# A change to a kernel

A Trainium2 kernel in raw Bass. Each change is traced through the code before it is run; then its result is given, and at the end why.

## The inputs

From the reference program:

~~~python
kernel_name = 'mk_perceiver_d1_seqx_r4_23d271'
~~~

The reference program's inputs, by name, type and shape:

~~~text
x: float32 [1, 128, 256]
ctx_1024: float32 [1, 12544, 256]
L0_xattn_Wq: float32 [256, 512]
L0_xattn_bq: float32 [512]
L0_xattn_Wk: float32 [256, 512]
L0_xattn_bk: float32 [512]
L0_xattn_Wv: float32 [256, 256]
L0_xattn_bv: float32 [256]
L0_xattn_Wo: float32 [256, 256]
L0_xattn_bo: float32 [256]
L0_xattn_pos_bias: float32 [1, 16, 1, 1]
L0_attn_W_in: float32 [256, 1024]
L0_attn_conv_w: float32 [512, 1, 4]
L0_attn_W_x: float32 [512, 32]
L0_attn_W_dt: float32 [16, 512]
L0_attn_b_dt: float32 [512]
L0_attn_W_Bp: float32 [16, 512]
L0_attn_D_param: float32 [512]
L0_attn_W_out: float32 [512, 256]
L0_ffn_k0: bool [512, 1024]
L0_ffn_k1: bool [1024, 1024]
L0_ffn_k2: bool [1024, 256]
L0_ffn_s0: float32 []
L0_ffn_s1: float32 []
L0_ffn_s2: float32 []
~~~

## The kernel

This version passes the check below. Parts that the changes do not touch are left out, as marked.

~~~python
import math
from contextlib import ExitStack
import concourse.bass as bass
from concourse import mybir
FP32 = mybir.dt.float32
BF16 = mybir.dt.bfloat16
F32R = mybir.dt.float32r
U8 = mybir.dt.uint8
I32 = mybir.dt.int32
ACT = mybir.ActivationFunctionType
ALU = mybir.AluOpType
AX = mybir.AxisListType
P = 128
D = 256
DK = D // P
H = 16
R = 32
DH = D // H
VW = DH + 1
TOPK = 32
S_LEN = 12544
TC = 7
TW = TC * P
HW = TW // 2
NT = S_LEN // TW
SUB = HW // 2
NSUB = TW // SUB
G = H * R // P
NPART = 3
RP = R * NPART
TURN_G = 2
KRING = 7
QUAD = 32
NQ = P // QUAD
DI = 512
DS = 16
CI = DI // P
TAPS = 4
F1 = 1024
NEG = -3.0e38
EPS = 1e-5
LINKS = 11
FLAG_T = 10
def perceiver_block(nc, a, out):
    ctx = ExitStack()
    with ctx:
        def sb(name, shape, dt=FP32):
            return ctx.enter_context(nc.sbuf_tensor(name, shape, dt))
        def pb(name, shape):
            return ctx.enter_context(nc.psum_tensor(name, shape, FP32))
        def sem(name):
            return ctx.enter_context(nc.semaphore(name))
        key_rows = nc.dram_tensor("key_rows", (H * RP, S_LEN), BF16, kind="Internal").ap()
        key_parts = key_rows.rearrange("(n s) c -> n s c", s=NPART)
        qry_rows = nc.dram_tensor("qry_rows", (H * RP, 2, P), BF16, kind="Internal").ap()
        qry_again = nc.dram_tensor("qry_again", (H * R, 2, P), BF16, kind="Internal").ap()
        qry_parts = qry_rows.rearrange("(g p s) b q -> p g s b q", g=G, s=NPART)
        qry_fourth = qry_again.rearrange("(g p) b q -> p g b q", g=G)
        value_rows = nc.dram_tensor("value_rows", (H, P, S_LEN // P * VW), FP32, kind="Internal").ap()
        def sb_below(name, shape, dt):
            with nc.sbuf_tensor(name, shape, dt) as tensor:
                return tensor
        ctx_split = sb_below("ctx_split", [P, 2, 2, DK, TW], F32R)
        scores2 = sb("scores", [P, 2, NT * TW])
        wkv_split = sb_below("wkv_split", [P, 2, DK * (G * P + D)], F32R)
        vhead = sb("vhead", [P, 2, S_LEN // P, VW])
        outT = sb("outT", [P, H + 1, P])
        select = sb("select", [P, VW])
        kring = sb("kring", [P, KRING * TW], BF16)
        probs = sb("probs", [P, 2, TW])
        pt = sb("pt", [P, 2, TW])
# ... lines 72 to 89 left out
        thr = sb("thr", [P, 2])
# ... lines 91 to 103 left out
        at = [2 * 2 * DK * TW]
        def view(base, lo, n):
            return base[:, lo:lo + n]
        def place(n):
            v = view(sflat, at[0], n)
            at[0] += n
            return v
        half = TW // 2
        ctx_sb = [place(TC * D).rearrange("p (c d) -> p c d", c=TC) for _ in range(2)]
        ctxT_hi, ctxT_lo = [[ctx_split[:, j, i] for i in range(2)] for j in range(2)]
        rest = [place(TW) for _ in range(2)]
        part1, part2, part3 = [[place(half).bitcast(BF16) for _ in range(G)] for _ in range(3)]
        vtile = [place(H * TC * VW).rearrange("p (h c w) -> p h c w", h=H, c=TC) for _ in range(2)]
        wkv = probs[:, :, :].rearrange("p a n -> p (a n)")[:, 0:DK * (G * P + D)]
        wk = wkv[:, 0:DK * G * P].rearrange("p (k n) -> p k n", k=DK)
        wv = wkv[:, DK * G * P:].rearrange("p (k n) -> p k n", k=DK)
        wkv_hi, wkv_lo = [wkv_split[:, j] for j in range(2)]
        wk_hi, wk_lo = [w[:, 0:DK * G * P].rearrange("p (k n) -> p k n", k=DK) for w in (wkv_hi, wkv_lo)]
        wv_hi, wv_lo = [w[:, DK * G * P:].rearrange("p (k n) -> p k n", k=DK) for w in (wkv_hi, wkv_lo)]
        wq = place(DK * G * P).rearrange("p (k n) -> p k n", k=DK)
        bv_bc = place(D)
        qf, qrest = place(G * P), place(G * P)
        qpart = [place(G * P // 2).bitcast(BF16) for _ in range(3)]
# ... lines 127 to 132 left out
        def room(n):
            v = view(sflat, NT * TW + vt[0], n)
            vt[0] += n
            return v
# ... lines 137 to 143 left out
        z_sb, conv, conv2, u, e1, e2, dt, sp, absd, keep, hs, y, bp, ub, sz = [c4() for _ in range(15)]
        xp = room(2 * P).rearrange("p (b n) -> p b n", b=2)
        FT = F1 // P
# ... lines 147 to 166 left out
        psO = pb("psO", [P, 512])
        psM = pb("psM", [P, 512])
        psH = (psO, psM)
# ... lines 170 to 175 left out
        s_wq = sem("query_weights_in")
# ... lines 177 to 179 left out
        s_one = sem("ones_ready")
# ... lines 181 to 184 left out
        s_xt = sem("xn_transposed")
        s_xc = sem("xnT_ready")
        s_qm = sem("q_projected")
        s_qp = sem("q_parts_ready")
        s_qw = sem("q_rows_written")
        s_qs = sem("q_stack_loaded")
        s_tp = sem("ctx_transposed")
# ... lines 192 to 198 left out
        s_kw = [sem(f"key_rows_written{g}") for g in range(G)]
        s_vm = sem("values_projected")
        s_v = sem("values_ready")
        s_kin = [sem(f"key_tile_in{i}") for i in range(KRING)]
        s_mm = sem("scores_in_psum")
        s_cp = sem("scores_in_sbuf")
        s_exp = sem("exp_ready")
        s_msk = sem("masked_ready")
        s_t1 = sem("probs_transposed")
        s_e0 = sem("pt_ready")
        s_pv = sem("weighted_sum_added")
        s_vw = [sem(f"values_written{i}") for i in range(2)]
        s_vin = [sem(f"values_in{i}") for i in range(2)]
# ... lines 212 to 223 left out
        T = {n: sem(n) for n in (
# ... lines 225 to 231 left out
        KW = 16 * NPART
        SMALL = 11
        def flat(v):
            return v.rearrange("p c n -> p (c n)")
        def scalar_tail(act):
            def wait(n):
                act.wait_ge(T[n], 1)
            def f(dst, src, func, done, **kw):
                nc.scalar.activation(dst, src, func, **kw).then_inc(T[done], 1)
# ... lines 241 to 261 left out
            def turn_rows(src, ready, done):
                pe.wait_ge(*ready)
                for k in range(DK):
                    last = nc.tensor.transpose(psM[:, k * P:(k + 1) * P], src[:, k * P:(k + 1) * P], ident[:, :])
                last.then_inc(T[done], 1)
# ... lines 267 to 304 left out
            def layer(w, rows, parts, ps, done):
                for ft in range(F1 // P):
                    for k in range(rows):
                        for i in range(3):
                            last = nc.tensor.matmul(ps[:, ft // 4, (ft % 4) * P:(ft % 4 + 1) * P],
                                                    w[:, k, ft * P:(ft + 1) * P], parts[i][:, k * P:(k + 1) * P],
                                                    start=(k == 0 and i == 0), stop=(k == rows - 1 and i == 2))
                last.then_inc(T[done], 1)
# ... lines 313 to 324 left out
        def vector_tail(dve):
            cnt = [0]
            def link(ins):
                cnt[0] += 1
                ins.then_inc(s_dv, 1)
                dve.wait_ge(s_dv, cnt[0])
            def each(make):
                for c in range(CI):
                    cnt[0] += 1
                    make(c).then_inc(s_dv, 1)
                dve.wait_ge(s_dv, cnt[0])
            V = nc.vector
            def norm(src, dst, var, std, ready):
                link(V.bn_stats(stats[:, :], src))
                link(V.bn_aggr(mv[:, :], stats[:, :]))
                V.tensor_scalar(mv[:, 1:2], mv[:, 1:2], EPS, None, ALU.add).then_inc(T[var], 1)
                dve.wait_ge(T[std], 1)
                link(V.reciprocal(rstd[:, 1:2], rstd[:, 0:1]))
                V.tensor_scalar(dst, src, mv[:, 0:1], rstd[:, 1:2], ALU.subtract, ALU.mult).then_inc(T[ready], 1)
# ... lines 344 to 399 left out
            def parts(src, n, dst, r):
                link(V.tensor_copy(dst[0][:, 0:n], src))
                link(V.tensor_tensor(out=r, in0=src, in1=dst[0][:, 0:n], op=ALU.subtract))
                link(V.tensor_copy(dst[1][:, 0:n], r))
                link(V.tensor_tensor(out=dst[2][:, 0:n], in0=r, in1=dst[1][:, 0:n], op=ALU.subtract))
# ... lines 405 to 420 left out
        def _(sp):
            def load_ctx(t, i):
                src = a["ctx_1024"][0][bass.ds(t * TW, TW), :] if not isinstance(t, int) \
                    else a["ctx_1024"][0][t * TW:(t + 1) * TW, :]
                sp.dma_start(ctx_sb[i], src.rearrange("(c p) d -> p c d", p=P)).then_inc(s_ctx[i], 16)
            def weights(dst, name, done):
                sp.dma_start(dst, a[name].rearrange("(k p) n -> p k n", p=P)).then_inc(done, 16)
# ... lines 428 to 433 left out
            def key_writes(t):
                for g in range(G):
                    u = G * t + g
                    cols = bass.ds(t * TW, TW)
                    rows = slice(g * P, (g + 1) * P)
                    sp.wait_ge(s_k1, u + 1)
                    sp.dma_start(key_parts[rows, 0, cols], part1[g]).then_inc(s_kw[g], 16)
                    sp.wait_ge(s_k2, u + 1)
                    sp.dma_start(key_parts[rows, 1, cols], part2[g]).then_inc(s_kw[g], 16)
                    sp.wait_ge(s_k3, u + 1)
                    sp.dma_start(key_parts[rows, 2, cols], part3[g]).then_inc(s_kw[g], 16)
            def value_writes(t, i):
                sp.wait_ge(s_v, TC * (t + 1))
                sp.dma_start(value_rows[:, :, bass.ds(t * TC * VW, TC * VW)].rearrange("h p n -> p h n"),
                             vtile[i].rearrange("p h c w -> p h (c w)")).then_inc(s_vw[i], 16)
            for t in range(2):
                sp.wait_ge(s_tp, 2 * (t + 1))
                load_ctx(t + 2, t)
                key_writes(t)
                value_writes(t, t)
            sp.wait_ge(s_qp, 2)
            q1, q2, q3, q0 = [v.rearrange("p (g q) -> p g q", g=G) for v in (qpart + [qzero])]
            for s, b, src in ((0, 0, q1), (1, 0, q1), (2, 0, q1), (0, 1, q3), (1, 1, q2), (2, 1, q2)):
# ... lines 457 to 467 left out
            sp.dma_start(qstack[RP:P, :, :, :], qry_again.rearrange("(h p) b q -> p h b q", p=R)).then_inc(s_qs, 16)
            def stream(h, t):
                cols = slice(t * TW, (t + 1) * TW)
                slot = slice((t % KRING) * TW, (t % KRING + 1) * TW)
                sp.dma_start(kring[0:RP, slot], key_rows[bass.ds(h * RP, RP), cols]).then_inc(s_kin[t % KRING], 16)
                sp.dma_start(kring[RP:P, slot], key_parts[bass.ds(h * R, R), 0, cols]).then_inc(s_kin[t % KRING], 16)
            sp.wait_ge(s_kw[0], KW * (NT - 2))
            for t in range(KRING):
                stream(0, t)
            for t in range(NT - 2, NT):
                key_writes(t)
                value_writes(t, t % 2)
            for g in range(G):
                sp.wait_ge(s_kw[g], KW * NT)
            for t in range(KRING, NT):
                sp.wait_ge(s_mm, t - KRING + 1)
                stream(0, t)
            with sp.Fori(1, H) as h:
                for t in range(NT):
                    sp.wait_ge(s_mm, h * NT + (t - KRING + 1))
                    stream(h, t)
            def bcast(dst, src, n):
                sp.dma_start(dst, src.rearrange("(o n) -> o n", o=1).broadcast_to([P, n])).then_inc(s_ld, 16)
            def cols(dst, src):
                sp.dma_start(dst, src.rearrange("(g p) -> p g", p=P), allow_slow_non_contiguous=True)\
                    .then_inc(s_ld, 16)
# ... lines 494 to 505 left out
            sp.dma_start(w_out, a["L0_attn_W_out"].rearrange("(k p) n -> p k n", p=P)).then_inc(s_w3, 16)
            sp.wait_ge(s_msk, (H - 2) * NT + W8T)
            for k, lo, rows, n in (("L0_ffn_k0", 0, K0R, F1), ("L0_ffn_k1", o1, K1R, F1), ("L0_ffn_k2", o2, K2R, D)):
                sp.dma_start(w8[:, lo:lo + rows * n].rearrange("p (k n) -> p k n", k=rows),
# ... lines 510 to 514 left out
        def _(pool):
            nc.gpsimd.memset(ident[:, :], 0.0).then_inc(s_id, 1)
            nc.gpsimd.memset(ones[:, :], 1.0).then_inc(s_one, 1)
            pool.wait_ge(s_id, 1)
            nc.gpsimd.affine_select(out=ident[:, :], in_=ident[:, :], compare_op=ALU.not_equal, fill=1.0, base=0,
                                    pattern=[[-1, P]], channel_multiplier=1).then_inc(s_id, 1)
            for i in range(2):
                nc.gpsimd.memset(vtile[i][:, :, :, DH:VW], 1.0).then_inc(s_one, 1)
            def third_part(t, g):
                pool.wait_ge(s_k2, G * t + g + 1)
                if not (isinstance(t, int) and t == 0):
                    pool.wait_ge(s_kw[g], KW * t)
                nc.gpsimd.tensor_tensor(out=part3[g], in0=rest[g % 2], in1=part2[g],
                                        op=ALU.subtract).then_inc(s_k3, 1)
# ... lines 529 to 533 left out
            for i in range(2):
                pool.wait_ge(s_vw[i], 16 * NT // 2)
            for i in range(2):
                pool.dma_start(vhead[:, i, :, :].rearrange("p c w -> p (c w)"), value_rows[i]).then_inc(s_vin[i], 16)
            with pool.Fori(0, (H - 2) // 2) as i:
                for j in range(2):
                    pool.wait_ge(s_pv, (2 * i + j + 1) * NT + 2)
                    pool.dma_start(vhead[:, j, :, :].rearrange("p c w -> p (c w)"),
                                   value_rows[bass.ds(2 * i + j + 2, 1)].rearrange("o p n -> (o p) n"))\
                        .then_inc(s_vin[j], 16)
            pool.wait_ge(s_w8, 48)
            pool.wait_ge(s_msk, (H - 1) * NT)
            for lo, n in ((0, o1), (o1, o2 - o1), (o2, K2R * D)):
                nc.gpsimd.tensor_scalar(wb[:, lo:lo + n], w8[:, lo:lo + n], 2.0, -1.0, ALU.mult,
                                        ALU.add).then_inc(s_wb, 1)
        @block.scalar
        def _(act):
            def bcast(dst, src, n, done):
                act.dma_start(dst, src.rearrange("(o n) -> o n", o=1).broadcast_to([P, n])).then_inc(done, 16)
            def cols(dst, src, done):
                act.dma_start(dst, src.rearrange("(g p) -> p g", p=P), allow_slow_non_contiguous=True)\
                    .then_inc(done, 16)
# ... lines 556 to 558 left out
            bcast(pos[:, :], a["L0_xattn_pos_bias"].rearrange("a h b c -> (a h b c)"), H, s_bq)
            def take_ctxT(t, i, k):
                act.wait_ge(s_tp, 2 * t + k + 1)
                if k == 0:
                    act.wait_ge(s_vm, TC * t)
                nc.scalar.activation(ctxT_hi[i][:, k, :], psTf[:, 0:TW], ACT.Copy).then_inc(s_ch, 1)
            def take_part1(t, g):
                u = G * t + g
                act.wait_ge(s_kp, u + 1)
                if not (isinstance(t, int) and t == 0):
                    act.wait_ge(s_kw[g], KW * t)
                nc.scalar.activation(part1[g].rearrange("p (a n) -> p a n", a=2), psA[g % 2][:, :, 0:HW],
                                     ACT.Identity, bias=bk[:, g:g + 1]).then_inc(s_k1, 1)
            def take_part2(t, g):
                act.wait_ge(s_r, G * t + g + 3)
                nc.scalar.activation(part2[g], rest[g % 2], ACT.Copy).then_inc(s_k2, 1)
            def key_tile(t, i, more):
                if more:
                    take_ctxT(t + 1, 1 - i, 0)
                for g in range(G):
                    if more and g == TURN_G:
                        take_ctxT(t + 1, 1 - i, 1)
                    take_part1(t, g)
                    if g > 0:
                        take_part2(t, g - 1)
                take_part2(t, G - 1)
            take_ctxT(0, 0, 0)
            take_ctxT(0, 0, 1)
            act.wait_ge(s_wload, 32)
            nc.scalar.activation(wkv_hi, wkv, ACT.Copy).then_inc(s_wh, 1)
            act.wait_ge(s_bkv, 32)
            key_tile(0, 0, True)
            act.wait_ge(s_sv, 1)
            nc.scalar.activation(rstd[:, 0:1], mv[:, 1:2], ACT.Sqrt).then_inc(s_sq, 1)
            key_tile(1, 1, True)
            act.wait_ge(s_xt, 1)
            nc.scalar.activation(xnT[:, :, :], psM[:, 0:D].rearrange("p (k n) -> p k n", k=DK),
                                 ACT.Copy).then_inc(s_xc, 1)
            with act.Fori(1, NT // 2 - 1) as i:
                for j in range(2):
                    key_tile(2 * i + j, j, True)
            key_tile(NT - 2, 0, True)
            key_tile(NT - 1, 1, False)
            def copy_scores(hA, par, t):
                n = hA * NT + t
                act.wait_ge(s_mm, n + 1)
                if not (isinstance(hA, int) and hA < 2):
                    act.wait_ge(s_msk, n - 2 * NT + 1)
                elif t == 0 and par == 0:
                    act.wait_ge(s_v, TC * NT)
                    act.wait_ge(s_k3, G * NT)
                elif t == 0:
                    for g in range(G):
                        act.wait_ge(s_kw[g], KW * NT)
                    for i in range(2):
                        act.wait_ge(s_vw[i], 8 * NT)
                nc.scalar.activation(scores2[:, par, t * TW:(t + 1) * TW].rearrange("p (a n) -> p a n", a=2),
                                     psA[t % 2][:, :, 0:HW], ACT.Copy).then_inc(s_cp, 1)
            def exps(hB, par, t):
                m = hB * NT + t
                if t == 0:
                    act.wait_ge(s_thr, hB + 1)
                act.wait_ge(s_t1, m + 1)
                nc.scalar.activation(probs[:, t % 2, :], scores2[:, par, t * TW:(t + 1) * TW], ACT.Exp,
                                     bias=nbias[:, par:par + 1]).then_inc(s_exp, 1)
            def take_pt(hB, t):
                m = hB * NT + t
                act.wait_ge(s_pv, m + 1)
                act.wait_ge(s_t1, m + 3)
                nc.scalar.activation(pt[:, t % 2, :], psTf[:, 0:TW], ACT.Copy).then_inc(s_e0, 1)
            def head(hB, hA, par, more=True):
                for t in range(NT):
                    if hB is not None and t + 1 < NT:
                        exps(hB, par, t + 1)
                    elif hB is not None and more:
                        exps(hB + 1, 1 - par, 0)
                    if hA is not None:
                        copy_scores(hA, par, t)
                    if hB is not None:
                        take_pt(hB, t)
# ... lines 639 to 648 left out
        def _(pe):
# ... lines 650 to 652 left out
            pe.sem_inc(s_e0, 1)
            pe.sem_inc(s_oev, 1)
            pe.wait_ge(s_id, 2)
            def project_queries():
                pe.wait_ge(s_xn, 1)
                pe.wait_ge(s_wq, 16)
                pe.wait_ge(s_v, 2 * TC)
                for k in range(DK):
                    last = nc.tensor.transpose(psM[:, k * P:(k + 1) * P], xn[:, k * P:(k + 1) * P], ident[:, :])
                last.then_inc(s_xt, 1)
                pe.wait_ge(s_xc, 1)
                for g in range(G):
                    for k in range(DK):
                        last = nc.tensor.matmul(psO[:, g * P:(g + 1) * P], wq[:, k, g * P:(g + 1) * P], xnT[:, k, :],
                                                start=(k == 0), stop=(k == DK - 1))
                last.then_inc(s_qm, 1)
            def turn_ctx(t, i, k):
                if k == 0:
                    n = (t // 2 + 1) if isinstance(t, int) else None
                    pe.wait_ge(s_ctx[i], 16 * n if n is not None else 8 * (t - i) + 16)
                pe.wait_ge(s_ct, 2 * t + k)
                for c in range(TC):
                    last = nc.tensor.transpose(psTf[:, c * P:(c + 1) * P], ctx_sb[i][:, c, k * P:(k + 1) * P],
                                               ident[:, :])
                last.then_inc(s_tp, 1)
            def project_keys(t, i, g):
                if g == 0:
                    pe.wait_ge(s_ct, 2 * t + 2)
                pe.wait_ge(s_r, G * t + g + 1)
                for a_ in range(2):
                    for k in range(DK):
                        for n, (w, x) in enumerate(((wk_hi, ctxT_hi), (wk_hi, ctxT_lo), (wk_lo, ctxT_hi))):
                            last = nc.tensor.matmul(psA[g % 2][:, a_, 0:HW], w[:, k, g * P:(g + 1) * P],
                                                    x[i][:, k, a_ * HW:(a_ + 1) * HW],
                                                    start=(k == 0 and n == 0), stop=(k == DK - 1 and n == 2))
                last.then_inc(s_kp, 1)
            def project_values(t, i, chunks):
                if 0 in chunks and not (isinstance(t, int) and t < 2):
                    pe.wait_ge(s_qp, 2)
                for c in chunks:
                    w = TC * t + c
                    bank = (psO, psM)[c % 2]
                    if c == 0 and not (isinstance(w, int) and w == 0):
                        pe.wait_ge(s_v, w)
                    elif c > 1:
                        pe.wait_ge(s_v, w - 1)
                    for k in range(DK):
                        for n, (x, w) in enumerate(((ctxT_hi, wv_hi), (ctxT_hi, wv_lo), (ctxT_lo, wv_hi))):
                            last = nc.tensor.matmul(bank[:, 0:D], x[i][:, k, c * P:(c + 1) * P], w[:, k, :],
                                                    start=(k == 0 and n == 0), stop=(k == DK - 1 and n == 2))
                    last.then_inc(s_vm, 1)
            def key_tile(t, i, more):
                if more:
                    turn_ctx(t + 1, 1 - i, 0)
                for g in range(G):
                    if more and g == TURN_G:
                        turn_ctx(t + 1, 1 - i, 1)
                    project_keys(t, i, g)
                    project_values(t, i, range(2 * g, min(2 * g + 2, TC)))
            turn_ctx(0, 0, 0)
            turn_ctx(0, 0, 1)
            pe.wait_ge(s_ws, 1)
            for t in range(2):
                key_tile(t, t, True)
            project_queries()
            with pe.Fori(1, NT // 2 - 1) as i:
                for j in range(2):
                    key_tile(2 * i + j, j, True)
            key_tile(NT - 2, 0, True)
            key_tile(NT - 1, 1, False)
            def score_tile(hA, t):
                n = hA * NT + t
                pe.wait_ge(s_kin[t % KRING], 32 * (2 * hA + t // KRING + 1))
                if not (isinstance(hA, int) and n < 2):
                    pe.wait_ge(s_cp, n - 1)
                for a_ in range(2):
                    cols = kring[:, (t % KRING) * TW + a_ * HW:(t % KRING) * TW + (a_ + 1) * HW]
                    for b in range(2):
                        lhsT = qstack[:, hA, b, :] if isinstance(hA, int) else qstack[:, bass.ds(hA, 1), b, :]\
                            .rearrange("p o q -> p (o q)")
                        last = nc.tensor.matmul(psA[t % 2][:, a_, 0:HW], lhsT, cols, start=(b == 0), stop=(b == 1))
                last.then_inc(s_mm, 1)
            def turn(hB, t):
                m = hB * NT + t
                pe.wait_ge(s_msk, m + 1)
                pe.wait_ge(s_e0, m + 1)
                for c in range(TC):
                    last = nc.tensor.transpose(psTf[:, c * P:(c + 1) * P], probs[:, t % 2, c * P:(c + 1) * P],
                                               ident[:, :])
                last.then_inc(s_t1, 1)
            def weigh(hB, par, t):
                m = hB * NT + t
                pe.wait_ge(s_e0, m + 2)
                if t == 0:
                    pe.wait_ge(s_oev, hB + 1)
                    pe.wait_ge(s_vin[par], 16 * (hB + 2 - par) // 2 if isinstance(hB, int) else 8 * (hB + 2 - par))
                for c in range(TC):
                    q = c % NQ
                    last = nc.tensor.matmul(psH[par][QUAD * q:QUAD * q + VW, 0:P], vhead[:, par, t * TC + c, :],
                                            pt[:, t % 2, c * P:(c + 1) * P], start=(t == 0 and c < NQ),
                                            stop=(t == NT - 1 and c >= TC - NQ))
                last.then_inc(s_pv, 1)
            def sum_flags(hT, par):
                pe.wait_ge(s_fl, hT + 1)
                nc.tensor.matmul(psH[par][0:1, 2 * P:2 * P + 1], flag[:, 0:1], ones[:, :], start=True, stop=True)\
                    .then_inc(s_fs, 1)
            def head(hB, hA, hT, par, more=True):
                for t in range(NT):
                    if hB is not None:
# ... lines 762 to 786 left out
        def _(dve):
            dve.sem_inc(s_r, 2)
            n_ln = [0]
            def link(ins):
                n_ln[0] += 1
                ins.then_inc(s_ln, 1)
                dve.wait_ge(s_ln, n_ln[0])
            def query_variance():
                dve.wait_ge(s_x0, 16)
                link(nc.vector.bn_stats(stats[:, :], x0[:, :]))
                link(nc.vector.bn_aggr(mv[:, :], stats[:, :]))
                nc.vector.tensor_scalar(mv[:, 1:2], mv[:, 1:2], EPS, None, ALU.add).then_inc(s_sv, 1)
            def query_norm():
                dve.wait_ge(s_sq, 1)
                link(nc.vector.reciprocal(rstd[:, 1:2], rstd[:, 0:1]))
                nc.vector.tensor_scalar(xn[:, :], x0[:, :], mv[:, 0:1], rstd[:, 1:2], ALU.subtract,
                                        ALU.mult).then_inc(s_xn, 1)
            def query_parts():
                dve.wait_ge(s_bq, 32)
                dve.wait_ge(s_qm, 1)
                for g in range(G):
                    link(nc.vector.tensor_scalar(qf[:, g * P:(g + 1) * P], psO[:, g * P:(g + 1) * P], bq[:, g:g + 1],
                                                 1.0 / math.sqrt(R), ALU.add, ALU.mult))
                link(nc.vector.tensor_copy(qpart[0], qf))
                link(nc.vector.tensor_tensor(out=qrest, in0=qf, in1=qpart[0], op=ALU.subtract))
                link(nc.vector.tensor_copy(qpart[1], qrest))
                nc.vector.tensor_tensor(out=qpart[2], in0=qrest, in1=qpart[1], op=ALU.subtract).then_inc(s_qp, 1)
                nc.vector.memset(qzero, 0.0).then_inc(s_qp, 1)
                dve.wait_ge(s_id, 2)
                link(nc.vector.tensor_tensor(out=select[:, :], in0=ident[:, 0:VW], in1=ident[:, QUAD:QUAD + VW],
                                             op=ALU.add))
                for q in range(2, NQ):
                    link(nc.vector.tensor_tensor(out=select[:, :], in0=select[:, :],
                                                 in1=ident[:, QUAD * q:QUAD * q + VW], op=ALU.add))
            def take_low(t, i, k):
                dve.wait_ge(s_ch, 2 * t + k + 1)
                nc.vector.tensor_tensor(out=ctxT_lo[i][:, k, :], in0=psTf[:, 0:TW], in1=ctxT_hi[i][:, k, :],
                                        op=ALU.subtract).then_inc(s_ct, 1)
            def key_tile(t, i, more):
                if more:
                    take_low(t + 1, 1 - i, 0)
                for g in range(G):
                    if more and g == TURN_G:
                        take_low(t + 1, 1 - i, 1)
                    u = G * t + g
                    dve.wait_ge(s_k1, u + 1)
                    if not (isinstance(t, int) and u < 2):
                        dve.wait_ge(s_k3, u - 1)
                    nc.vector.scalar_tensor_tensor(
                        out=rest[g % 2].rearrange("p (a n) -> p a n", a=2), in0=psA[g % 2][:, :, 0:HW],
                        scalar=bk[:, g:g + 1], in1=part1[g].rearrange("p (a n) -> p a n", a=2),
                        op0=ALU.add, op1=ALU.subtract).then_inc(s_r, 1)
                    for c in range(2 * g, min(2 * g + 2, TC)):
                        w = TC * t + c
                        dve.wait_ge(s_vm, w + 1 + TC)
                        if c == 0 and not (isinstance(t, int) and t < 2):
                            dve.wait_ge(s_vw[i], 8 * (t - i))
                        nc.vector.tensor_tensor(out=vtile[i][:, :, c, 0:DH],
                                                in0=(psO, psM)[c % 2][:, 0:D].rearrange("p (h d) -> p h d", h=H),
                                                in1=bv_bc.rearrange("p (h d) -> p h d", h=H), op=ALU.add)\
                            .then_inc(s_v, 1)
            take_low(0, 0, 0)
            take_low(0, 0, 1)
            dve.wait_ge(s_wh, 1)
            nc.vector.tensor_tensor(out=wkv_lo, in0=wkv, in1=wkv_hi, op=ALU.subtract).then_inc(s_ws, 1)
            query_variance()
            dve.wait_ge(s_one, 3)
            dve.wait_ge(s_bkv, 32)
            key_tile(0, 0, True)
            query_norm()
            key_tile(1, 1, True)
            query_parts()
            with dve.Fori(1, NT // 2 - 1) as i:
                for j in range(2):
                    key_tile(2 * i + j, j, True)
            key_tile(NT - 2, 0, True)
            key_tile(NT - 1, 1, False)
            def mask(hB, par, t):
                m = hB * NT + t
                dve.wait_ge(s_exp, m + 1)
                nc.vector.scalar_tensor_tensor(out=probs[:, t % 2, :], in0=scores2[:, par, t * TW:(t + 1) * TW],
                                               scalar=thr[:, par:par + 1], in1=probs[:, t % 2, :], op0=ALU.is_ge,
                                               op1=ALU.mult).then_inc(s_msk, 1)
            def take_candidates(hA, par, t):
                n = hA * NT + t
                dve.wait_ge(s_cp, n + 1)
                dve.nop(nofuse=True)
                for j in range(NSUB):
                    i = t * NSUB + j
                    last = nc.vector.max(cand[:, par, 8 * i:8 * i + 8],
                                         scores2[:, par, t * TW + j * SUB:t * TW + (j + 1) * SUB])
                last.then_inc(s_max, 1)
            def threshold_steps(hT, par):
                c = cand[:, par, :]
                step = [0]
                def done():
                    dve.wait_ge(s_lk, hT * LINKS + step[0])
                    dve.nop(nofuse=True)
                def count(ins):
                    step[0] += 1
                    ins.then_inc(s_lk, 1)
                def bound():
                    dve.wait_ge(s_max, (hT + 1) * NT)
                    count(nc.vector.tensor_reduce(flag[:, 1:2], c.rearrange("p (s e) -> p s e", e=8)[:, :, 7:8]
                                                  .rearrange("p s e -> p (s e)"), AX.X, ALU.max))
                def largest(r):
                    done()
                    count(nc.vector.max(top[:, 8 * r:8 * r + 8], c))
                def remove(r):
                    done()
                    count(nc.vector.match_replace(c, top[:, 8 * r:8 * r + 8], c, NEG))
                def raise_flag():
                    dve.wait_ge(s_lk, hT * LINKS + step[0])
                    nc.vector.tensor_tensor(out=flag[:, 0:1], in0=flag[:, 1:2], in1=top[:, TOPK - 1:TOPK],
                                            op=ALU.is_ge).then_inc(s_fl, 1)
                def read_flag():
                    dve.wait_ge(s_fs, hT + 1)
                    nc.vector.tensor_copy(flag_i[:, :], psH[par][0:1, 2 * P:2 * P + 1]).then_inc(s_fi, 1)
                def finish():
                    dve.wait_ge(s_fi, hT + 1)
                    dve.nop(nofuse=True)
                    flagged = dve.value_load(flag_i[0:1, 0:1], min_val=0, max_val=P)
                    with dve.If(flagged > 0):
                        general_threshold(par)
                    pcol = pos[:, hT:hT + 1] if isinstance(hT, int) else pos[:, bass.ds(hT, 1)]
                    count(nc.vector.tensor_copy(thr[:, par:par + 1], top[:, TOPK - 1:TOPK]))
                    count(nc.vector.tensor_tensor(out=rowmax[:, 0:1], in0=top[:, 0:1], in1=pcol, op=ALU.add))
                    dve.wait_ge(s_lk, hT * LINKS + step[0])
                    assert step[0] == LINKS - 1, step[0]
                    nc.vector.tensor_tensor(out=nbias[:, par:par + 1], in0=pcol, in1=rowmax[:, 0:1],
                                            op=ALU.subtract).then_inc(s_lk, 1)
                    dve.wait_ge(s_lk, (hT + 1) * LINKS)
                    dve.sem_inc(s_thr, 1)
                steps = [bound]
                for r in range(TOPK // 8):
                    steps.append(lambda r=r: largest(r))
                    if r + 1 < TOPK // 8:
                        steps.append(lambda r=r: remove(r))
                steps.append(raise_flag)
                assert len(steps) == FLAG_T - 1
                return steps, read_flag, finish
            def general_threshold(par):
                cnt = [0]
                def chain(ins):
                    cnt[0] += 1
                    ins.then_inc(s_gen, 1)
                    dve.wait_ge(s_gen, cnt[0])
                def fold(src):
                    chain(nc.vector.tensor_copy(merge[:, TOPK:TOPK + SUB], src))
                    for r in range(TOPK // 8):
                        chain(nc.vector.max(top[:, 8 * r:8 * r + 8], merge[:, :]))
                        chain(nc.vector.match_replace(merge[:, :], top[:, 8 * r:8 * r + 8], merge[:, :], NEG))
                    chain(nc.vector.tensor_copy(merge[:, 0:TOPK], top[:, :]))
                    dve.sem_clear(s_gen)
                    cnt[0] = 0
# ... lines 942 to 946 left out
            def take_output(hO, par):
                dve.wait_ge(s_pv, hO * NT + 2)
                dst = outT[:, hO, :] if isinstance(hO, int) else \
                    outT[:, bass.ds(hO, 1), :].rearrange("p o q -> p (o q)")
                nc.vector.tensor_copy(dst, psH[par][:, 0:P]).then_inc(s_oev, 1)
            def head(hB, hA, hT, par):
                steps, read_flag, finish = threshold_steps(hT, 1 - par) if hT is not None else ([], None, None)
                for t in range(NT):
                    if hB is not None:
                        mask(hB, par, t)
                        if t == 1:
                            take_output(hB, 1 - par)
                    if t > 0 and hA is not None:
# ... lines 960 to 977 left out
def kernel(**inputs):
# ... lines 979 to 984 left out
    for name, value in inputs.items():
# ... lines 986 to 989 left out
        handles[name] = nc.dram_tensor(f"in_{name}", v.shape, _mybir.dt.from_np(v.dtype), kind="ExternalInput").ap()
    out = nc.dram_tensor("out_0", (1, P, D), _mybir.dt.float32, kind="ExternalOutput").ap()
# ... lines 992 to 995 left out
~~~

## The check

Each version is built for the chip and then run in the instruction-level simulator with its race detector on. The run must end, and the outputs must be finite and agree with the reference within bounds. A version can fail by a data race, a semaphore race, a deadlock, NaN or inf, wrong values, a read of memory that it has not written, or a refusal by the build. The simulator fills memory that was never written with NaN and refuses most reads of bytes that still belong to an earlier tile.

## Change 1, to the kernel above

~~~diff
--- before.py
+++ after.py
@@ -17,6 +17,7 @@
 R = 32
 DH = D // H
 VW = DH + 1
+VT = 128
 TOPK = 32
 S_LEN = 12544
 TC = 7
@@ -29,6 +30,7 @@
 NPART = 3
 RP = R * NPART
 TURN_G = 2
+C0 = 4
 KRING = 7
 QUAD = 32
 NQ = P // QUAD
@@ -56,14 +58,14 @@
         qry_again = nc.dram_tensor("qry_again", (H * R, 2, P), BF16, kind="Internal").ap()
         qry_parts = qry_rows.rearrange("(g p s) b q -> p g s b q", g=G, s=NPART)
         qry_fourth = qry_again.rearrange("(g p) b q -> p g b q", g=G)
-        value_rows = nc.dram_tensor("value_rows", (H, P, S_LEN // P * VW), FP32, kind="Internal").ap()
+        value_rows = nc.dram_tensor("value_rows", (H, P, NT * VT), FP32, kind="Internal").ap()
         def sb_below(name, shape, dt):
             with nc.sbuf_tensor(name, shape, dt) as tensor:
                 return tensor
         ctx_split = sb_below("ctx_split", [P, 2, 2, DK, TW], F32R)
         scores2 = sb("scores", [P, 2, NT * TW])
         wkv_split = sb_below("wkv_split", [P, 2, DK * (G * P + D)], F32R)
-        vhead = sb("vhead", [P, 2, S_LEN // P, VW])
+        vhead = sb("vhead", [P, 2, NT, VT])
         outT = sb("outT", [P, H + 1, P])
         select = sb("select", [P, VW])
         kring = sb("kring", [P, KRING * TW], BF16)
@@ -111,16 +113,19 @@
         half = TW // 2
         ctx_sb = [place(TC * D).rearrange("p (c d) -> p c d", c=TC) for _ in range(2)]
         ctxT_hi, ctxT_lo = [[ctx_split[:, j, i] for i in range(2)] for j in range(2)]
+        rest_at = at[0]
         rest = [place(TW) for _ in range(2)]
         part1, part2, part3 = [[place(half).bitcast(BF16) for _ in range(G)] for _ in range(3)]
-        vtile = [place(H * TC * VW).rearrange("p (h c w) -> p h c w", h=H, c=TC) for _ in range(2)]
+        vfull = [place(H * VT) for _ in range(2)]
+        vtile = [v.rearrange("p (h n) -> p h n", h=H)[:, :, 0:TC * VW].rearrange("p h (c w) -> p h c w", c=TC)
+                 for v in vfull]
         wkv = probs[:, :, :].rearrange("p a n -> p (a n)")[:, 0:DK * (G * P + D)]
         wk = wkv[:, 0:DK * G * P].rearrange("p (k n) -> p k n", k=DK)
         wv = wkv[:, DK * G * P:].rearrange("p (k n) -> p k n", k=DK)
         wkv_hi, wkv_lo = [wkv_split[:, j] for j in range(2)]
         wk_hi, wk_lo = [w[:, 0:DK * G * P].rearrange("p (k n) -> p k n", k=DK) for w in (wkv_hi, wkv_lo)]
         wv_hi, wv_lo = [w[:, DK * G * P:].rearrange("p (k n) -> p k n", k=DK) for w in (wkv_hi, wkv_lo)]
-        wq = place(DK * G * P).rearrange("p (k n) -> p k n", k=DK)
+        wq = pt[:, :, :].rearrange("p a n -> p (a n)")[:, 0:DK * G * P].rearrange("p (k n) -> p k n", k=DK)
         bv_bc = place(D)
         qf, qrest = place(G * P), place(G * P)
         qpart = [place(G * P // 2).bitcast(BF16) for _ in range(3)]
@@ -185,6 +190,7 @@
         s_xt = sem("xn_transposed")
         s_xc = sem("xnT_ready")
         s_qm = sem("q_projected")
+        s_qt = sem("q_taken")
         s_qp = sem("q_parts_ready")
         s_qw = sem("q_rows_written")
         s_qs = sem("q_stack_loaded")
@@ -203,6 +209,7 @@
         s_mm = sem("scores_in_psum")
         s_cp = sem("scores_in_sbuf")
         s_exp = sem("exp_ready")
+        s_msf = sem("masked_first_chunks")
         s_msk = sem("masked_ready")
         s_t1 = sem("probs_transposed")
         s_e0 = sem("pt_ready")
@@ -444,8 +451,8 @@
                     sp.dma_start(key_parts[rows, 2, cols], part3[g]).then_inc(s_kw[g], 16)
             def value_writes(t, i):
                 sp.wait_ge(s_v, TC * (t + 1))
-                sp.dma_start(value_rows[:, :, bass.ds(t * TC * VW, TC * VW)].rearrange("h p n -> p h n"),
-                             vtile[i].rearrange("p h c w -> p h (c w)")).then_inc(s_vw[i], 16)
+                sp.dma_start(value_rows[:, :, bass.ds(t * VT, VT)].rearrange("h p n -> p h n"),
+                             vfull[i].rearrange("p (h n) -> p h n", h=H)).then_inc(s_vw[i], 16)
             for t in range(2):
                 sp.wait_ge(s_tp, 2 * (t + 1))
                 load_ctx(t + 2, t)
@@ -471,17 +478,19 @@
                 slot = slice((t % KRING) * TW, (t % KRING + 1) * TW)
                 sp.dma_start(kring[0:RP, slot], key_rows[bass.ds(h * RP, RP), cols]).then_inc(s_kin[t % KRING], 16)
                 sp.dma_start(kring[RP:P, slot], key_parts[bass.ds(h * R, R), 0, cols]).then_inc(s_kin[t % KRING], 16)
-            sp.wait_ge(s_kw[0], KW * (NT - 2))
-            for t in range(KRING):
-                stream(0, t)
             for t in range(NT - 2, NT):
                 key_writes(t)
                 value_writes(t, t % 2)
-            for g in range(G):
-                sp.wait_ge(s_kw[g], KW * NT)
+                if t == NT - 2:
+                    sp.wait_ge(s_kw[0], KW * (NT - 2))
+                    for n in range(KRING):
+                        stream(0, n)
+            sp.wait_ge(s_kw[0], KW * NT)
             for t in range(KRING, NT):
                 sp.wait_ge(s_mm, t - KRING + 1)
                 stream(0, t)
+            for g in range(1, G):
+                sp.wait_ge(s_kw[g], KW * NT)
             with sp.Fori(1, H) as h:
                 for t in range(NT):
                     sp.wait_ge(s_mm, h * NT + (t - KRING + 1))
@@ -519,7 +528,7 @@
             nc.gpsimd.affine_select(out=ident[:, :], in_=ident[:, :], compare_op=ALU.not_equal, fill=1.0, base=0,
                                     pattern=[[-1, P]], channel_multiplier=1).then_inc(s_id, 1)
             for i in range(2):
-                nc.gpsimd.memset(vtile[i][:, :, :, DH:VW], 1.0).then_inc(s_one, 1)
+                nc.gpsimd.memset(vfull[i], 1.0).then_inc(s_one, 1)
             def third_part(t, g):
                 pool.wait_ge(s_k2, G * t + g + 1)
                 if not (isinstance(t, int) and t == 0):
@@ -534,11 +543,11 @@
             for i in range(2):
                 pool.wait_ge(s_vw[i], 16 * NT // 2)
             for i in range(2):
-                pool.dma_start(vhead[:, i, :, :].rearrange("p c w -> p (c w)"), value_rows[i]).then_inc(s_vin[i], 16)
+                pool.dma_start(vhead[:, i, :, :].rearrange("p t n -> p (t n)"), value_rows[i]).then_inc(s_vin[i], 16)
             with pool.Fori(0, (H - 2) // 2) as i:
                 for j in range(2):
                     pool.wait_ge(s_pv, (2 * i + j + 1) * NT + 2)
-                    pool.dma_start(vhead[:, j, :, :].rearrange("p c w -> p (c w)"),
+                    pool.dma_start(vhead[:, j, :, :].rearrange("p t n -> p (t n)"),
                                    value_rows[bass.ds(2 * i + j + 2, 1)].rearrange("o p n -> (o p) n"))\
                         .then_inc(s_vin[j], 16)
             pool.wait_ge(s_w8, 48)
@@ -583,17 +592,17 @@
                         take_part2(t, g - 1)
                 take_part2(t, G - 1)
             take_ctxT(0, 0, 0)
-            take_ctxT(0, 0, 1)
             act.wait_ge(s_wload, 32)
             nc.scalar.activation(wkv_hi, wkv, ACT.Copy).then_inc(s_wh, 1)
+            take_ctxT(0, 0, 1)
             act.wait_ge(s_bkv, 32)
             key_tile(0, 0, True)
             act.wait_ge(s_sv, 1)
             nc.scalar.activation(rstd[:, 0:1], mv[:, 1:2], ACT.Sqrt).then_inc(s_sq, 1)
-            key_tile(1, 1, True)
             act.wait_ge(s_xt, 1)
             nc.scalar.activation(xnT[:, :, :], psM[:, 0:D].rearrange("p (k n) -> p k n", k=DK),
                                  ACT.Copy).then_inc(s_xc, 1)
+            key_tile(1, 1, True)
             with act.Fori(1, NT // 2 - 1) as i:
                 for j in range(2):
                     key_tile(2 * i + j, j, True)
@@ -606,6 +615,7 @@
                     act.wait_ge(s_msk, n - 2 * NT + 1)
                 elif t == 0 and par == 0:
                     act.wait_ge(s_v, TC * NT)
+                elif par == 0 and (t + 1) * TW > rest_at and t * TW <= rest_at:
                     act.wait_ge(s_k3, G * NT)
                 elif t == 0:
                     for g in range(G):
@@ -653,14 +663,15 @@
             pe.sem_inc(s_e0, 1)
             pe.sem_inc(s_oev, 1)
             pe.wait_ge(s_id, 2)
-            def project_queries():
+            def turn_queries():
                 pe.wait_ge(s_xn, 1)
-                pe.wait_ge(s_wq, 16)
-                pe.wait_ge(s_v, 2 * TC)
+                pe.wait_ge(s_v, TC)
                 for k in range(DK):
                     last = nc.tensor.transpose(psM[:, k * P:(k + 1) * P], xn[:, k * P:(k + 1) * P], ident[:, :])
                 last.then_inc(s_xt, 1)
-                pe.wait_ge(s_xc, 1)
+            def project_queries():
+                pe.wait_ge(s_wq, 16)
+                pe.wait_ge(s_v, TC + 2 * TURN_G)
                 for g in range(G):
                     for k in range(DK):
                         last = nc.tensor.matmul(psO[:, g * P:(g + 1) * P], wq[:, k, g * P:(g + 1) * P], xnT[:, k, :],
@@ -687,8 +698,6 @@
                                                     start=(k == 0 and n == 0), stop=(k == DK - 1 and n == 2))
                 last.then_inc(s_kp, 1)
             def project_values(t, i, chunks):
-                if 0 in chunks and not (isinstance(t, int) and t < 2):
-                    pe.wait_ge(s_qp, 2)
                 for c in chunks:
                     w = TC * t + c
                     bank = (psO, psM)[c % 2]
@@ -708,13 +717,18 @@
                     if more and g == TURN_G:
                         turn_ctx(t + 1, 1 - i, 1)
                     project_keys(t, i, g)
+                    if isinstance(t, int) and t == 1 and g == 0:
+                        pe.wait_ge(s_xc, 1)
+                    if isinstance(t, int) and t == 1 and g == TURN_G:
+                        project_queries()
+                        pe.wait_ge(s_qt, 1)
                     project_values(t, i, range(2 * g, min(2 * g + 2, TC)))
             turn_ctx(0, 0, 0)
             turn_ctx(0, 0, 1)
             pe.wait_ge(s_ws, 1)
-            for t in range(2):
-                key_tile(t, t, True)
-            project_queries()
+            key_tile(0, 0, True)
+            turn_queries()
+            key_tile(1, 1, True)
             with pe.Fori(1, NT // 2 - 1) as i:
                 for j in range(2):
                     key_tile(2 * i + j, j, True)
@@ -734,9 +748,15 @@
                 last.then_inc(s_mm, 1)
             def turn(hB, t):
                 m = hB * NT + t
-                pe.wait_ge(s_msk, m + 1)
+                halves = isinstance(hB, int) and hB >= H - 2
+                if halves:
+                    pe.wait_ge(s_msf, m - (H - 2) * NT + 1)
+                else:
+                    pe.wait_ge(s_msk, m + 1)
                 pe.wait_ge(s_e0, m + 1)
                 for c in range(TC):
+                    if halves and c == C0:
+                        pe.wait_ge(s_msk, m + 1)
                     last = nc.tensor.transpose(psTf[:, c * P:(c + 1) * P], probs[:, t % 2, c * P:(c + 1) * P],
                                                ident[:, :])
                 last.then_inc(s_t1, 1)
@@ -748,7 +768,7 @@
                     pe.wait_ge(s_vin[par], 16 * (hB + 2 - par) // 2 if isinstance(hB, int) else 8 * (hB + 2 - par))
                 for c in range(TC):
                     q = c % NQ
-                    last = nc.tensor.matmul(psH[par][QUAD * q:QUAD * q + VW, 0:P], vhead[:, par, t * TC + c, :],
+                    last = nc.tensor.matmul(psH[par][QUAD * q:QUAD * q + VW, 0:P], vhead[:, par, t, c * VW:(c + 1) * VW],
                                             pt[:, t % 2, c * P:(c + 1) * P], start=(t == 0 and c < NQ),
                                             stop=(t == NT - 1 and c >= TC - NQ))
                 last.then_inc(s_pv, 1)
@@ -801,12 +821,14 @@
                 link(nc.vector.reciprocal(rstd[:, 1:2], rstd[:, 0:1]))
                 nc.vector.tensor_scalar(xn[:, :], x0[:, :], mv[:, 0:1], rstd[:, 1:2], ALU.subtract,
                                         ALU.mult).then_inc(s_xn, 1)
-            def query_parts():
+            def take_queries():
                 dve.wait_ge(s_bq, 32)
                 dve.wait_ge(s_qm, 1)
                 for g in range(G):
                     link(nc.vector.tensor_scalar(qf[:, g * P:(g + 1) * P], psO[:, g * P:(g + 1) * P], bq[:, g:g + 1],
                                                  1.0 / math.sqrt(R), ALU.add, ALU.mult))
+                dve.sem_inc(s_qt, 1)
+            def query_parts():
                 link(nc.vector.tensor_copy(qpart[0], qf))
                 link(nc.vector.tensor_tensor(out=qrest, in0=qf, in1=qpart[0], op=ALU.subtract))
                 link(nc.vector.tensor_copy(qpart[1], qrest))
@@ -822,7 +844,7 @@
                 dve.wait_ge(s_ch, 2 * t + k + 1)
                 nc.vector.tensor_tensor(out=ctxT_lo[i][:, k, :], in0=psTf[:, 0:TW], in1=ctxT_hi[i][:, k, :],
                                         op=ALU.subtract).then_inc(s_ct, 1)
-            def key_tile(t, i, more):
+            def key_tile(t, i, more, between=None):
                 if more:
                     take_low(t + 1, 1 - i, 0)
                 for g in range(G):
@@ -836,6 +858,8 @@
                         out=rest[g % 2].rearrange("p (a n) -> p a n", a=2), in0=psA[g % 2][:, :, 0:HW],
                         scalar=bk[:, g:g + 1], in1=part1[g].rearrange("p (a n) -> p a n", a=2),
                         op0=ALU.add, op1=ALU.subtract).then_inc(s_r, 1)
+                    if g == TURN_G and between:
+                        between()
                     for c in range(2 * g, min(2 * g + 2, TC)):
                         w = TC * t + c
                         dve.wait_ge(s_vm, w + 1 + TC)
@@ -846,21 +870,29 @@
                                                 in1=bv_bc.rearrange("p (h d) -> p h d", h=H), op=ALU.add)\
                             .then_inc(s_v, 1)
             take_low(0, 0, 0)
-            take_low(0, 0, 1)
             dve.wait_ge(s_wh, 1)
             nc.vector.tensor_tensor(out=wkv_lo, in0=wkv, in1=wkv_hi, op=ALU.subtract).then_inc(s_ws, 1)
+            take_low(0, 0, 1)
             query_variance()
             dve.wait_ge(s_one, 3)
             dve.wait_ge(s_bkv, 32)
             key_tile(0, 0, True)
             query_norm()
-            key_tile(1, 1, True)
+            key_tile(1, 1, True, take_queries)
             query_parts()
             with dve.Fori(1, NT // 2 - 1) as i:
                 for j in range(2):
                     key_tile(2 * i + j, j, True)
             key_tile(NT - 2, 0, True)
             key_tile(NT - 1, 1, False)
+            def mask_first(hB, par, t):
+                dve.wait_ge(s_exp, hB * NT + t + 1)
+                nc.vector.scalar_tensor_tensor(out=probs[:, t % 2, 0:C0 * P], in0=scores2[:, par, t * TW:t * TW + C0 * P],
+                                               scalar=thr[:, par:par + 1], in1=probs[:, t % 2, 0:C0 * P], op0=ALU.is_ge,
+                                               op1=ALU.mult).then_inc(s_msf, 1)
+                nc.vector.scalar_tensor_tensor(out=probs[:, t % 2, C0 * P:], in0=scores2[:, par, t * TW + C0 * P:(t + 1) * TW],
+                                               scalar=thr[:, par:par + 1], in1=probs[:, t % 2, C0 * P:], op0=ALU.is_ge,
+                                               op1=ALU.mult).then_inc(s_msk, 1)
             def mask(hB, par, t):
                 m = hB * NT + t
                 dve.wait_ge(s_exp, m + 1)
@@ -953,7 +985,7 @@
                 steps, read_flag, finish = threshold_steps(hT, 1 - par) if hT is not None else ([], None, None)
                 for t in range(NT):
                     if hB is not None:
-                        mask(hB, par, t)
+                        (mask if hA is not None else mask_first)(hB, par, t)
                         if t == 1:
                             take_output(hB, 1 - par)
                     if t > 0 and hA is not None:
~~~

### Trace

1. Hunks in order.
- Constants `VT = 128`, `C0 = 4`.
- `value_rows` becomes (16, 128, 14*128), and `vhead` becomes [P, 2, 14, 128].
- `rest_at` is recorded. `vfull` places 2 x 2048 floats and `vtile` views it. `wq` moves from `sflat` to `pt`.
- New semaphores `s_qt` and `s_msf`.
- SP: `value_writes` moves full 128-float rows, the first streams move between tiles 12 and 13, and the `s_kw[1..3]` waits move behind head 0.
- Pool: memset of all of `vfull`, and `vhead` loads in the new shape.
- ACT: `wkv_hi` before `take_ctxT(0,0,1)`, the `xnT` copy before `key_tile(1)`, and the `s_k3` wait moved in `copy_scores`.
- PE: `turn_queries`, `project_queries` inside tile 1, the `s_qp` wait removed, a split `turn`, and a new `vhead` index.
- DVE: `take_queries` as `between`, `wkv_lo` before `take_low(0,0,1)`, and `mask_first`.

2. Value layout. `vfull[i]` is [P, 2048], viewed as h=16, n=128. `vtile` takes columns 0:119, which is 7*17, so c=6 ends at 119. Who writes columns 119..127 before the DMA reads them? `nc.gpsimd.memset(vfull[i], 1.0)` does. DVE writes `0:DH` only after `dve.wait_ge(s_one, 3)`, and the count is ones + two memsets = 3. SP waits `s_v`, which follows that wait. Column 16 of each chunk stays 1.0. The last write covers 13*128..1792, the end of the row. The load is 1792 to 1792 elements, and PE reads `c * VW:(c + 1) * VW`, at most 119. The layout agrees.

3. Space. `place` before: 3808 for vtile plus 1024 for wq. Now it is 4096, so later `sflat` views move down 736 floats. `vhead` goes from 13328 to 14336 bytes, growth 1008. `wkv_split` (12288 bytes) lies under it. Pool loads `vhead` after both `s_vw` reach 112, so after `s_v` 98 and after the last PE value matmul. PE matmuls complete in program order, so key reads of `wk_hi` are over too.

4. `wq` in `pt`: 1024 of 1792 floats, fp32. PE reads it after `s_wq` 16. The first overwrite is `take_pt`, which waits `s_t1`, incremented by PE after `project_queries`. The load line is left out. SP's printed lines between its first loop and `sp.wait_ge(s_qp, 2)` hold no load, and before the change `s_qp` already needed it, so it must be issued earlier. It needs nothing from tile 1's end.

5. Startup order. PE `turn_ctx(0,0,1)` waits `s_ct` 1, from `take_low(0,0,0)`. ACT then writes `wkv_hi` after `s_wload`, and DVE waits `s_wh`, writes `wkv_lo`, then waits `s_ch` 2. ACT gives that after `s_tp` 2. PE waits `s_ws`, then `s_ct` 2 before `turn_ctx(1,1,0)` reuses `psTf`. There is no cycle.

6. Does the query path close a cycle? After `key_tile(0)`: ACT waits `s_sv` and gives `s_sq`. DVE finishes tile 0 (needing only PE tile-0 work), takes `s_sq` and gives `s_xn`. PE waits `s_xn` and `s_v` 7, transposes into `psM` and gives `s_xt`. ACT copies and gives `s_xc`, then enters `key_tile(1)`. PE meanwhile writes `psTf` and `psA`, and waits `s_xc` before chunk 1 touches `psM`. All edges run forward.

7. Tile 1, g=2. PE: `turn_ctx(2,0,1)`, `project_keys` (waits `s_r` 7 = pre-increment 2 plus u 0..4), then `s_v` 7+4=11. DVE reaches 11 after chunks 0..3, done at g=1. DVE at g=2 takes low, waits `s_k1` 7, writes `rest`, then enters `take_queries` on `s_qm`. PE's four groups fill `psO`, whose last reader, chunk 2, is inside the 11. PE then waits `s_qt`, raised by `dve.sem_inc(s_qt, 1)` after every `link` has waited. A bare increment signals no completion, but those waits supply it. Chunk 4 then overwrites `psO` safely, and the removed `s_qp` wait guarded only that read. `n_ln` still counts in issue order.

8. SP tail. The wait `s_kw[0] >= 48*12` now comes after `key_writes(12)`. Could tile 12's increments fill it while tile 11 is in flight? The Trainium skill's DMA page warns that two DMAs sharing one semaphore can do that. ACT's `take_part1(12, 0)` waits `act.wait_ge(s_kw[g], KW * t)` = 576 before producing `part1[0]`, and SP issues tile 12's first write only after `s_k1` 49. So 576 was reached by tiles 0..11 alone, and tiles 0..6 are in DRAM. Tile 12 and 13 writes touch other columns.

9. Head 0 tiles 7..13 need only group 0 (heads 0..3), covered by `s_kw[0]` 48*14. Groups 1..3 are waited before the `Fori` that reaches head 4. Slot reuse keeps `s_mm >= t - 6`. None of the moved waits depends on scores.

10. `copy_scores`. `rest_at` = 7168 + 2*1792 = 10752 = 12*896, so the condition holds only at t=12 (at t=11, 12*896 > 10752 is false). Tiles 0..11 cover `ctx_split` and `ctx_sb`, whose last readers precede `s_v` 98. `rest` occupies 10752..12544, tiles 12 and 13 exactly. Its last Pool reader is covered by `s_k3` 56, waited at t=12 on the same engine. Head 1, t=0 still falls to the `s_kw`/`s_vw` branch, which covers the parts and 17920..22016 of `vfull`.

11. `mask_first`. The columns are 0:512 and 512:896, both inputs in SBUF from partition 0. For m=196, `s_msf` wait 1; for m=223, wait 28. PE takes chunks 0..3 after `s_msf` and c=4 after `s_msk`. `s_msk` still rises once per tile. Does its increment cover the first half's reads for the later overwrites of scores? The Trainium skill's VectorE page has the next operation start only once the pipe empties, and PE's `s_t1` also follows `s_msf`. Slot reuse of `probs` still waits `s_t1`.

12. `head` is partly left out: whether DVE's `hA is None` matches PE's integer `hB >= H - 2` is not printed. With 16 heads and scores two heads ahead, `hA` is None for 14 and 15 in both.

13. Nothing found fails. The riskiest new access is the query projection into `psO` mid-tile, closed by `pe.wait_ge(s_v, TC + 2 * TURN_G)` and `pe.wait_ge(s_qt, 1)`. The early streams are closed by ACT's wait on `s_kw[0]`. The remaining doubt lies in unseen calls of `head`. The forecast is a pass.

Verdict before the run: it passes the check (chance of passing: 86 in 100).

### Result

The version passed the check.

## Why change 1 passed

A near version failed with a data race:

~~~text
PsumBankConflict: PSUM bank conflict (core 0): PE WRITE(psO) and the earlier DVE READ(psO) both use PSUM bank 6, partitions 0-31, and nothing orders them: the earlier instruction is DVE instruction #27 and engine PE is only synchronized with DVE instructions through #25.
Prior Instruction I-5058 : DVE TensorTensor wait:S[values_projected]>=17 out=[dt.float32@scores_set+20002:[[25088, 128], [128, 16], [1, 16]]] in=[dt.float32@psO_set:[[512, 128], [1, 256]], dt.float32@scores_set+22016:[[25088, 128], [1, 256]]] op=AluOpType.add  update:S[values_ready]++1
[cut]
~~~

From that version to this one:

~~~diff
--- before.py
+++ after.py
@@ -672,4 +672,5 @@
             def project_queries():
                 pe.wait_ge(s_wq, 16)
+                pe.wait_ge(s_v, TC + 2 * TURN_G)
                 for g in range(G):
                     for k in range(DK):
~~~

The easiest place to break is the query projection, now in the middle of tile 1. `project_queries` writes all 512 columns of `psO`, the bank from which DVE still takes tile 1's chunk 2.

At that point the last PE wait on `s_v` is the one before chunk 3: `w` is 10, so `pe.wait_ge(s_v, w - 1)` asks only for 9, meaning DVE is through chunk 1. The later waits on `s_ct` (5) and `s_r` (7) name DVE work from before chunk 0 of tile 1. The passing version adds `pe.wait_ge(s_v, TC + 2 * TURN_G)`, which is 11, the count after chunks 0 to 3.

The near version lacks that line, and its message names the pair. The DVE read of `psO` waits `values_projected>=17`, which is `w + 1 + TC` with `w` 9, chunk 2. It is DVE instruction #27, while PE is synchronized only through #25. The printed order gives chunk 1, the `rest` operation, then chunk 2, so #25 is chunk 1.

The deciding rule comes from the message and the PSUM page: two engines must not use one bank and quadrant unordered. Afterwards `pe.wait_ge(s_qt, 1)` holds chunk 4 until the linked reads of `psO` are done. The near version on a chip: not run.

The trace in hindsight. The forecast was right. Step 7 decided it: its 11 is the count after chunks 0 to 3, and the near version's message confirms the danger. Step 11 is false in "start only once the pipe empties": the VectorE page says a next operation that is not held starts earlier, and that the DRAIN is no visibility fence. The `probs` half is closed by PE's waits on `s_msf` and `s_msk` before `s_t1`. For scores, SP's load into `w8` and Pool's conversion into `wb` take only `s_msk` as their printed wait on the masks. Where `w8` and `wb` lie is in left-out lines; the simulator accepted both, and the step did not examine them. The other recounted numbers agree, including 22016, which the message prints. Step 4's load of `wq` and step 12's head calls rested on left-out lines; the pass settles both for the simulator.

To carry over. When a matmul group is moved into a loop that alternates PSUM banks, count which reader of the target bank the last preceding wait covers. A wait sized for the neighbouring bank's chunk can leave the newest reader open.
